# A change to a kernel

A Trainium2 kernel in raw Bass. Each change is traced through the code before it is run; then its result is given, and at the end why.

## The inputs

From the reference program:

~~~python
kernel_name = 'mk_macaron_d1_jaxref_r4_72dc9d'
~~~

The reference program's inputs, by name, type and shape:

~~~text
L0_attn_x: float32 [1, 4096, 256]
L0_attn_W_q: float32 [256, 1024]
L0_attn_W_k: float32 [256, 1024]
L0_attn_W_v: float32 [256, 1024]
L0_attn_W_gate: float32 [256, 1024]
L0_attn_b_gate: float32 [1024]
L0_attn_W_o: float32 [1024, 256]
L0_ffn_router_w: float32 [256, 8]
L0_ffn_router_b: float32 [8]
L0_ffn_w_c_fc: float32 [8, 256, 1024]
L0_ffn_b_c_fc: float32 [8, 1, 1024]
L0_ffn_w_gate: float32 [8, 256, 1024]
L0_ffn_b_gate: float32 [8, 1, 1024]
L0_ffn_w_c_proj: float32 [8, 1024, 256]
L0_ffn_b_c_proj: float32 [8, 1, 256]
~~~

## The kernel

This version passes the check below. Parts that the changes do not touch are left out, as marked.

~~~python
from contextlib import ExitStack
import concourse.bass as bass
from concourse import mybir
ALU = mybir.AluOpType
ACT = mybir.ActivationFunctionType
AX_X = mybir.AxisListType.X
F32 = mybir.dt.float32
F32R = mybir.dt.float32r
BF16 = mybir.dt.bfloat16
U32 = mybir.dt.uint32
P = 128
T = 4096
C = 256
KC = C // P
TILES = T // P
EPS = 1e-5
E = 8
TOPK = 2
HID = 1024
HJ = HID // P
CAP = int(1.2 * TOPK * T // E)
ROWS = E * CAP
PICKS = TOPK * TILES
SKIP = 1 << 17
BIG = 1e30
GROUPS = [(s, min(512, CAP - s)) for s in range(0, CAP, 512)]
GROUP_TILES = [[(o, min(P, n - o)) for o in range(0, n, P)] for _, n in GROUPS]
Y_TILES = sum(len(t) for t in GROUP_TILES)
NG = len(GROUPS)
UNITS = NG * HJ
HEADS = 16
DH = 64
# ... lines 33 to 41 stand in the diff
CONSTS = 7
ATT_CLEARS = 5
RING = 16
assert ROWS % CLEAR_ROWS == 0 and NG == 3 and Y_TILES % 2 == 0
class Steps:
    def __init__(self, eng, sem):
        self.eng, self.sem, self.base, self.n = eng, sem, 0, 0
    def after(self, ins):
        ins.then_inc(self.sem, 1)
        self.n += 1
        self.eng.wait_ge(self.sem, self.base + self.n)
# ... lines 53 to 59 left out
def macaron(nc, x_in, w_q, w_k, w_v, w_gate, b_gate, w_o, router_w, router_b,
            w_fc, b_fc, w_g, b_g, w_proj, b_proj, out):
    with ExitStack() as ctx:
        def sb(name, shape, dt=F32):
            return ctx.enter_context(nc.sbuf_tensor(name, shape, dt))
        def sem(name):
            return ctx.enter_context(nc.semaphore(name))
        expert_in = nc.dram_tensor("expert_in", (ROWS, C), F32, kind="Internal").ap()
        expert_out = nc.dram_tensor("expert_out", (ROWS, C), F32, kind="Internal").ap()
        x = sb("x", [P, TILES, C])
        wide = sb("wide", [P, 8192])
        temp = sb("temp", [P, 2048])
        rows = sb("rows", [P, 1024])
# ... lines 73 to 75 left out
        before = sb("before", [P, P], BF16)
        head_of = sb("head_of", [P, 2])
        limit = sb("limit", [P, HALF], BF16)
        rank = sb("rank", [P, E])
        router = sb("router", [P, KC, E])
        router_bias = sb("router_bias", [P, E])
        rstd = sb("rstd", [P, TILES])
        read_slot = sb("read_slot", [P, PICKS], U32)
        weight1 = sb("weight1", [P, TILES])
        weight2 = sb("weight2", [P, TILES])
# ... lines 86 to 88 left out
        stats = sb("stats", [P, TILES, 6])
# ... lines 90 to 92 left out
        state_sum = sb("state_sum", [P, P])
        long = sb("long", [1, E], U32)
        def part(t, at, *dims):
            n = 1
            for d in dims:
                n *= d
            v = t[:, at:at + n]
            names = "abc"[:len(dims)]
            if len(dims) == 1:
                return v
            return v.rearrange(f"p ({' '.join(names)}) -> p {' '.join(names)}",
                               **{names[i]: dims[i] for i in range(1, len(dims))})
        xn = part(wide, 0, TILES, C)
        raw_fc = part(wide, 0, KC, HID)
        raw_g = part(wide, 2048, KC, HID)
        raw_proj = part(wide, 4096, HJ, C)
        xg = [part(wide, 6144, 4, C), part(wide, 7168, 4, C)]
        got = part(wide, 0, RING, TOPK, C)
        g_sb = [part(temp, 0, 512), part(temp, 512, 512)]
        hg = [part(temp, 1024, 512), part(temp, 1536, 512)]
        y_sb = part(rows, 0, 2, C)
        y_bias = part(rows, 512, C)
        fc_hi, fc_lo, gw_hi, gw_lo = (part(halves, 2048 * i, KC, HID) for i in range(4))
        pr_hi, pr_lo = (part(halves, 2048 * i, HJ, C) for i in (4, 5))
        s_hi = [part(halves, 12288 + 8192 * i, HJ, 512) for i in range(2)]
# ... lines 118 to 137 stand in the diff
        qd = [part(wide, 5136, SUPER, P), part(wide, 5648, SUPER, P)]
        kd = part(wide, 6160, SUPER, P)
        prob = [part(wide, 6672, SUPER, P), part(wide, 7184, SUPER, P)]
        stats_now = part(wide, 7696, SUPER, 6)
        mean_now, var_now, rstd_now = (part(wide, 7720 + SUPER * i, SUPER) for i in range(3))
        kdt = part(temp, 0, SUPER, P)
        state_in = part(temp, 512, SUPER, P)
        state = part(temp, 1024, NPAIR, P)
        xna = part(rows, 0, SUPER, C)
        raw_w = [part(wide, 2048 * i, 2048) for i in range(4)] + [part(temp, 0, 2048)]
        wq, wk, wz, wv = ([part(halves, 4096 * i, KC, 1024), part(halves, 4096 * i + 2048, KC, 1024)]
                          for i in range(4))
        wo = [part(halves, 16384, NPAIR, C), part(halves, 18432, NPAIR, C)]
        xa = [part(halves, 20480, KC, SW), part(halves, 21504, KC, SW)]
        ot = [part(halves, 22528, NPAIR, SW), part(halves, 26624, NPAIR, SW)]
        got4 = part(halves, 30720, SUPER, TOPK, C).bitcast(F32)
        bank = [ctx.enter_context(nc.psum_tensor(f"bank{i}", [P, 512], F32)) for i in range(8)]
        x_loaded = [sem(f"x_loaded{i}") for i in range(4)]
# ... lines 156 to 159 left out
        cleared = sem("cleared")
        bias_turned, bias_set = sem("bias_turned"), sem("bias_set")
        stats_made, x_settled = sem("stats_made"), sem("x_settled")
        dve_steps = sem("dve_steps")
        act_steps = sem("act_steps")
        var_made = sem("var_made")
        std_made = sem("std_made")
        xn_made = sem("xn_made")
        xn_turned = sem("xn_turned")
        xnt_copied = sem("xnt_copied")
# ... lines 170 to 176 stand in the diff
        fc_staged = sem("fc_staged")
        proj_staged = sem("proj_staged")
        fc_hi_made, fc_split = sem("fc_hi_made"), sem("fc_split")
        proj_hi_made, proj_split = sem("proj_hi_made"), sem("proj_split")
        bias_loaded = sem("bias_loaded")
        xg_loaded = [sem("xg_loaded0"), sem("xg_loaded1")]
# ... lines 183 to 213 left out
        def has_last_group(eng, e):
            return eng.value_load(long[0:1, bass.ds(e, 1)], min_val=0, max_val=1)
# ... lines 216 to 220 left out
        def _(sp):
            sp.dma_start(router[:], router_w.rearrange("(a p) e -> p a e", p=P)).then_inc(small_loaded, 16)
            sp.dma_start(router_bias[:], router_b.rearrange("(a e) -> a e", a=1).to_broadcast([P, E])).then_inc(small_loaded, 16)
            sp.dma_start(rows[0:E * HJ, 0:P], b_fc.rearrange("e a (j p) -> (e a j) p", p=P)).then_inc(small_loaded, 16)
            sp.dma_start(rows[0:E * HJ, P:2 * P], b_g.rearrange("e a (j p) -> (e a j) p", p=P)).then_inc(small_loaded, 16)
            sp.dma_start(rows[0:NPAIR, 2 * P:3 * P], b_gate.rearrange("(j p) -> j p", p=P)).then_inc(small_loaded, 16)
            for i in range(4):
                n = TILES // 4
                sp.dma_start(x[:, i * n:(i + 1) * n, :],
                             x_in[0, i * n * P:(i + 1) * n * P, :].rearrange(tok, p=P)).then_inc(x_loaded[i], 16)
            sp.wait_ge(zero_made, 1)
            for at in range(0, ROWS, CLEAR):
                n = min(CLEAR, ROWS - at) // CLEAR_ROWS
                sp.dma_start(expert_in[at:at + n * CLEAR_ROWS, :].rearrange("(p a) c -> p (a c)", a=CLEAR_ROWS),
                             as_f32(halves[0:n, 0:CLEAR_ROWS * C])).then_inc(cleared, 16)
            def load_rows(r, e, n):
# ... lines 237 to 239 left out
                s, m = GROUPS[n]
                full = m // P
                at = e * CAP + s
                sp.dma_start(xg[buf][:, 0:full, :],
                             expert_in[bass.ds(at, full * P), :].rearrange(tok, p=P)).then_inc(xg_loaded[buf], 16)
                if m % P:
                    sp.dma_start(xg[buf][0:m % P, full, :],
                                 expert_in[bass.ds(at + full * P, m % P), :]).then_inc(xg_loaded[buf], 16)
# ... lines 248 to 254 left out
            def load_bias(r, e):
                sp.dma_start(y_bias, b_proj[e].to_broadcast([P, C])).then_inc(bias_loaded, 16)
            def store_y(r, e, t):
# ... lines 258 to 261 left out
                at = e * CAP + GROUPS[n][0] + o
                sp.dma_start(expert_out[bass.ds(at, m), :], y_sb[0:m, t % 2, :]).then_inc(y_stored[t % 2], 16)
# ... lines 264 to 268 left out
            def expert(r, e, last):
# ... lines 270 to 273 left out
                elif r == 0:
# ... lines 275 to 281 left out
                    load_rows(r, e + 1, 0)
                    load_rows(r, e + 1, 1)
                elif r == 0:
                    stage_attention(4, s_split, E * UNITS)
                for t in range(4, Y_TILES):
                    store_y(r, e, t)
# ... lines 288 to 294 stand in the diff
                sp.wait_ge(scattered[2], quarter)
                stage_proj(r, 0)
                sp.wait_ge(scattered[3], quarter)
                load_rows(r, 0, 0)
                load_rows(r, 0, 1)
                load_bias(r, 0)
# ... lines 301 to 303 left out
            with sp.Fori(0, TILES) as i:
                sp.wait_ge(combined, TILES + i + 1)
                sp.dma_start(out[0, bass.ds(i * P, P), :], x[:, bass.ds(i, 1), :].rearrange("p a c -> p (a c)")).then_inc(stored, 16)
            sp.wait_ge(stored, TILES * 16)
        @block.gpsimd
        def _(pool):
            steps = Steps(pool, pool_steps)
            steps.after(nc.gpsimd.memset(ident[:], 0.0))
            steps.after(nc.gpsimd.memset(causal[:], 1.0))
            steps.after(nc.gpsimd.memset(before[:], 1.0))
            steps.after(nc.gpsimd.memset(head_of[:], 1.0))
            nc.gpsimd.affine_select(out=ident[:], in_=ident[:], compare_op=ALU.not_equal, fill=1.0, base=0,
                                    pattern=[[-1, P]], channel_multiplier=1).then_inc(consts_made, 1)
            nc.gpsimd.affine_select(out=causal[:], in_=causal[:], compare_op=ALU.is_ge, fill=0.0, base=0,
                                    pattern=[[1, P]], channel_multiplier=-1).then_inc(consts_made, 1)
            nc.gpsimd.affine_select(out=before[:], in_=before[:], compare_op=ALU.is_gt, fill=0.0, base=0,
                                    pattern=[[1, P]], channel_multiplier=-1).then_inc(consts_made, 1)
            nc.gpsimd.affine_select(out=head_of[:, 0:1], in_=head_of[:, 0:1], compare_op=ALU.is_ge, fill=0.0,
                                    base=DH - 1, pattern=[[0, 1]], channel_multiplier=-1).then_inc(consts_made, 1)
            nc.gpsimd.affine_select(out=head_of[:, 1:2], in_=head_of[:, 1:2], compare_op=ALU.is_ge, fill=0.0,
                                    base=-DH, pattern=[[0, 1]], channel_multiplier=1).then_inc(consts_made, 1)
            nc.gpsimd.memset(limit[:], LIMIT).then_inc(consts_made, 1)
# ... lines 326 to 338 stand in the diff
                for i in range(TILES):
                    if i >= ring:
                        pool.wait_ge(combined, r * TILES + i - ring + 1)
                    for k in range(TOPK):
                        j = k * TILES + i
                        pool.indirect_dma_start(buffers[:, i % ring, k, :], None, expert_out,
                                                bass.IndirectOffsetOnAxis(ap=read_slot[:, j:j + 1], axis=0)
                                                ).then_inc(rows_got[i % ring], 16)
        @block.tensor
        def _(pe):
            pe.wait_ge(consts_made, CONSTS)
            pe.wait_ge(small_loaded, 16 * 5)
            for n, (k, at) in enumerate(((E * HJ, 0), (E * HJ, P), (NPAIR, 2 * P))):
                pe.transpose(bank[n][:, 0:k], rows[0:k, at:at + P], ident[0:k, 0:k]).then_inc(bias_turned, 1)
            def route(r):
                def turn_xn(s):
                    pe.wait_ge(xn_made, (r * NSUP + s + 1) * SUPER)
                    for kc in range(KC):
                        for b in range(SUPER):
# ... lines 358 to 363 stand in the diff
                        turn_xn(s + 1)
                    pe.wait_ge(xnt_copied, (r * NSUP + s + 1) * KC)
                    for b in range(SUPER):
                        i = s * SUPER + b
                        for kc in range(KC):
# ... lines 369 to 377 stand in the diff
                pe.wait_ge(xg_loaded[buf], [u * 48 + 16, u * 16 + 16, u * 48 + 48][n])
                pe.wait_ge(xt_split, u * NG + n)
                for kc in range(KC):
                    for i, (o, m) in enumerate(GROUP_TILES[n]):
                        t = pe.transpose(bank[6 + kc][:, o:o + m], xg[buf][0:m, i, kc * P:(kc + 1) * P],
                                         ident[0:m, 0:m])
                t.then_inc(xg_turned, 1)
            def up(r, e, n, js):
                u = r * E + e
                buf, w = n % 2, GROUPS[n][1]
# ... lines 388 to 391 left out
                for j in js:
# ... lines 393 to 396 left out
                    for at, hi_lo in ((0, (fc_hi, fc_lo)), (2, (gw_hi, gw_lo))):
                        ps = [(kc, a, v) for kc in range(KC) for a, v in passes(hi_lo, (xt_hi[buf], xt_lo[buf]))]
                        for i, (kc, a, v) in enumerate(ps):
                            m = pe.matmul(bank[at + b][:, 0:w], a[:, kc, j * P:(j + 1) * P], v[:, kc, 0:w],
                                          start=(i == 0), stop=(i == len(ps) - 1))
                    m.then_inc(up_done, 1)
            def down(r, e, n):
# ... lines 404 to 408 left out
                for i, (o, m) in enumerate(GROUP_TILES[n]):
# ... lines 410 to 414 left out
                    for k, (j, a, v) in enumerate(ps):
                        mm = pe.matmul(bank[4 + t % 2][0:m, 0:C], a[:, j, o:o + m], v[:, j, :],
                                       start=(k == 0), stop=(k == len(ps) - 1))
                    mm.then_inc(y_done, 1)
            def expert(r, e, last):
                first, second = range(HJ // 2), range(HJ // 2, HJ)
                up(r, e, 0, first)
                turn(r, e, 1)
                up(r, e, 0, second)
                up(r, e, 1, first)
# ... lines 425 to 439 left out
            def attention():
                def turn_x(s):
                    pe.wait_ge(xna_made, s * SUPER + SUPER)
                    for kc in range(KC):
                        for b in range(SUPER):
                            m = pe.transpose(bank[kc][:, b * P:(b + 1) * P], xna[:, b, kc * P:(kc + 1) * P], ident[:])
                    m.then_inc(xna_turned, 1)
                def project(at, w, g):
                    ps = [(kc, a, v) for kc in range(KC) for a, v in passes(w, xa)]
                    for i, (kc, a, v) in enumerate(ps):
                        m = pe.matmul(bank[at][:], a[:, kc, g * P:(g + 1) * P], v[:, kc, :],
# ... lines 451 to 457 left out
                def values(s):
                    for b in range(SUPER):
                        for half in range(2):
# ... lines 461 to 463 left out
                            ps = [(kc, a, v) for kc in range(KC) for a, v in passes(xa, wv)]
                            for i, (kc, a, v) in enumerate(ps):
                                m = pe.matmul(bank[5 + n % 2][:], a[:, kc, b * P:(b + 1) * P],
                                              v[:, kc, half * 512:(half + 1) * 512],
# ... lines 468 to 470 left out
                def scores(s, g):
                    G = s * NPAIR + g
                    pe.wait_ge(qk_made, G + 1)
                    for c in range(SUPER):
                        m = pe.transpose(bank[6][:, c * P:(c + 1) * P], kd[:, c, :], ident[:])
# ... lines 476 to 478 left out
                    for c in range(SUPER):
                        for h in range(2):
                            hp = slice(h * DH, (h + 1) * DH)
                            m = pe.matmul(bank[3 + h][:, c * P:(c + 1) * P], kd[hp, c, :], qd[g % 2][hp, c, :],
                                          start=True, stop=True)
                    m.then_inc(scores_done, 1)
                def additions(s, g):
# ... lines 486 to 489 left out
                    for c in range(SUPER):
                        m = pe.matmul(bank[7][:, c * P:(c + 1) * P], kdt[:, c, :], v_sb[:, c, g * P:(g + 1) * P],
                                      start=True, stop=True)
                    m.then_inc(kv_done, 1)
                def outputs(s, g):
# ... lines 495 to 498 left out
                    for c in range(SUPER):
                        pe.wait_ge(state_ready, G * SUPER + c + 1)
                        cols = slice(c * P, (c + 1) * P)
                        pe.matmul(bank[5][:, cols], state_in[:, c, :], qd[g % 2][:, c, :],
                                  start=True, stop=False, skip_group_check=True)
                        for h in range(2):
                            m = pe.matmul(bank[5][h * DH:(h + 1) * DH, cols],
# ... lines 506 to 508 left out
                def out_projection(s):
                    pe.wait_ge(ot_split, s * NPAIR + NPAIR)
                    for b in range(SUPER):
# ... lines 512 to 514 left out
                        for i, (g, a, v) in enumerate(ps):
                            m = pe.matmul(bank[3 + b % 2][:, 0:C], a[:, g, b * P:(b + 1) * P], v[:, g, :],
                                          start=(i == 0), stop=(i == len(ps) - 1))
                        m.then_inc(wo_done, 1)
                def supertile(s, last):
                    for g in range(NPAIR):
# ... lines 521 to 524 left out
                        scores(s, g)
# ... lines 526 to 533 left out
                    if not last:
                        pe.wait_ge(xa_split, (s + 1) * KC + KC)
# ... lines 536 to 545 left out
                pe.wait_ge(xa_split, KC)
# ... lines 547 to 549 left out
                with pe.Fori(0, NSUP - 1) as s:
                    supertile(s, False)
                supertile(NSUP - 1, True)
            for r in range(2):
                route(r)
                turn(r, 0, 0)
                pe.wait_ge(long_made, r + 1)
                with pe.Fori(0, E - 1) as e:
                    expert(r, e, False)
                expert(r, E - 1, True)
                if r == 0:
                    attention()
        @block.scalar
        def _(act):
# ... lines 564 to 578 stand in the diff
                at = (slice(None), k % 4 // 2, slice(k % 2 * 512, k % 2 * 512 + 512))
                copy(hi[at], raw[at]).then_inc(fc_hi_made, 1)
            def split_attention(n):
                w = (wq, wk, wz, wv, wo)[n]
                act.wait_ge(aw_staged[n], 16)
                copy(w[0].rearrange("p a n -> p (a n)"), raw_w[n]).then_inc(aw_hi_made, 1)
            def turned(r, e, n):
                w, buf = GROUPS[n][1], n % 2
                act.wait_ge(xg_turned, (r * E + e) * NG + n + 1)
                for kc in range(KC):
                    copy(xt_hi[buf][:, kc, 0:w], bank[6 + kc][:, 0:w]).then_inc(xt_hi_made, 1)
            def expert(r, e, last):
                u = r * E + e
                def gate(unit):
                    w, b, j = GROUPS[unit // HJ][1], unit % 2, unit % HJ
                    act.wait_ge(up_done, u * UNITS + unit + 1)
                    nc.scalar.activation(g_sb[b][:, 0:w], bank[2 + b][:, 0:w], ACT.Identity,
                                         bias=bias_now[:, j:j + 1]).then_inc(g_copied, 1)
                def silu(unit):
                    n, j, b = unit // HJ, unit % HJ, unit % 2
                    w = GROUPS[n][1]
# ... lines 600 to 628 left out
                elif r == 0:
                    split_attention(0)
                    split_attention(1)
            def attention():
# ... lines 633 to 635 left out
                def deviation4(s):
                    act.wait_ge(var4_made, s + 1)
                    nc.scalar.activation(rstd_now, rstd_now, ACT.Sqrt).then_inc(std4_made, 1)
                def split_x(s):
                    act.wait_ge(xna_turned, s + 1)
                    for kc in range(KC):
                        copy(xa[0][:, kc, :], bank[kc][:]).then_inc(xa_hi_made, 1)
                def log_decay(s, g, first=False):
                    G = s * NPAIR + g
                    act.wait_ge(z_done, G + 1)
                    if not first:
                        act.wait_ge(qk_made, G)
                    gate = far[:, :, :, 0:HALF]
                    z = bank[2][:].rearrange("p (a h n) -> p a h n", h=2, n=HALF)
# ... lines 650 to 659 left out
                def turned_keys(s, g):
                    act.wait_ge(k_turned, s * NPAIR + g + 1)
                    copy(kdt.rearrange("p a n -> p (a n)"), bank[6][:]).then_inc(kdt_copied, 1)
                def split_o(s, g):
                    act.wait_ge(o_done, s * NPAIR + g + 1)
                    copy(ot[0][:, g, :], bank[5][:]).then_inc(ot_hi_made, 1)
                def values(s):
                    for n in range(2 * SUPER):
                        act.wait_ge(v_done, s * 8 + n + 1)
                        copy(v_sb[:, n // 2, n % 2 * 512:n % 2 * 512 + 512], bank[5 + n % 2][:]).then_inc(v_copied, 1)
# ... lines 670 to 687 left out
                deviation4(0)
                split_x(0)
                log_decay(0, 0, first=True)
                decays(0, 0)
                values(0)
                with act.Fori(0, NSUP - 1) as s:
# ... lines 694 to 700 stand in the diff
                    split_fc(r * E, k)
                turned(r, 0, 0)
                act.wait_ge(long_made, r + 1)
                with act.Fori(0, E - 1) as e:
                    expert(r, e, False)
                expert(r, E - 1, True)
# ... lines 707 to 709 left out
        def _(dve):
# ... lines 711 to 715 left out
            for n, o in enumerate((bias_fc, bias_g, bias_gate)):
                dve.wait_ge(bias_turned, n + 1)
                steps.after(v.tensor_scalar(o[:], bank[n][:, 0:o.shape[1]], -1.0 if o is bias_gate else 1.0, None,
                                            ALU.mult))
            def tile_of(t, i):
                return t[:, bass.ds(i, 1), :].rearrange("p a c -> p (a c)")
            def tile_stats(i):
                return v.bn_stats(tile_of(stats, i), tile_of(x, i))
            def variance(halves_of, mean, var, out_):
                mean1, sq1, mean2, sq2 = (halves_of[:, :, n] for n in (1, 2, 4, 5))
                steps.after(v.tensor_tensor(out_, mean1, mean2, ALU.subtract))
                steps.after(v.tensor_tensor(out_, out_, out_, ALU.mult))
                steps.after(v.tensor_tensor(var, sq1, sq2, ALU.add))
                steps.after(v.tensor_scalar(var, var, 1.0 / C, EPS, ALU.mult, ALU.add))
# ... lines 730 to 783 stand in the diff
                steps.after(v.scalar_tensor_tensor(weight2[:], weight2[:], 0.5, weight1[:], ALU.mult, ALU.mult))
                steps.after(v.tensor_scalar(weight1[:], weight1[:], 0.5, None, ALU.mult))
            def split_fc(done, k):
                raw, hi, lo = ((raw_fc, fc_hi, fc_lo), (raw_g, gw_hi, gw_lo))[k // 4]
                at = (slice(None), k % 4 // 2, slice(k % 2 * 512, k % 2 * 512 + 512))
                dve.wait_ge(fc_hi_made, done + k + 1)
                v.tensor_tensor(lo[at], raw[at], as_f32(hi[at]), ALU.subtract).then_inc(fc_split, 1)
            def split_attention(n):
                w = (wq, wk, wz, wv, wo)[n]
                dve.wait_ge(aw_hi_made, n + 1)
                v.tensor_tensor(w[1].rearrange("p a n -> p (a n)"), raw_w[n],
                                as_f32(w[0].rearrange("p a n -> p (a n)")), ALU.subtract).then_inc(aw_split, 1)
            def turned(r, e, n):
                w, buf = GROUPS[n][1], n % 2
                for kc in range(KC):
                    dve.wait_ge(xt_hi_made, ((r * E + e) * NG + n) * KC + kc + 1)
                    i = v.tensor_tensor(xt_lo[buf][:, kc, 0:w], bank[6 + kc][:, 0:w],
                                        as_f32(xt_hi[buf][:, kc, 0:w]), ALU.subtract)
                i.then_inc(xt_split, 1)
            def expert(r, e, last):
                u = r * E + e
                def product(unit):
                    w, b, col = GROUPS[unit // HJ][1], unit % 2, e * HJ + unit % HJ
# ... lines 807 to 809 left out
                    v.scalar_tensor_tensor(hg[b][:, 0:w], bank[b][:, 0:w], bias_fc[:, bass.ds(col, 1)],
                                           g_sb[b][:, 0:w], ALU.add, ALU.mult).then_inc(hg_made, 1)
                def low(unit):
                    n, j, b = unit // HJ, unit % HJ, unit % 2
                    w, buf = GROUPS[n][1], n % 2
                    dve.wait_ge(s_hi_made, u * UNITS + unit + 1)
                    v.tensor_tensor(s_lo[buf][:, j, 0:w], hg[b][:, 0:w], as_f32(s_hi[buf][:, j, 0:w]),
                                    ALU.subtract).then_inc(s_split, 1)
                def project_low(k):
                    dve.wait_ge(proj_hi_made, u * 4 + k + 1)
                    at = (slice(None), slice(2 * k, 2 * k + 2), slice(None))
                    v.tensor_tensor(pr_lo[at], raw_proj[at], as_f32(pr_hi[at]), ALU.subtract).then_inc(proj_split, 1)
                def y_out(t):
# ... lines 823 to 826 left out
                    v.tensor_tensor(y_sb[0:m, t % 2, :], bank[4 + t % 2][0:m, 0:C], y_bias[0:m, :],
                                    ALU.add).then_inc(y_copied, 1)
                v.tensor_scalar(bias_now[:], bias_g[:, bass.ds(e * HJ, HJ)], 1.0, None, ALU.mult
# ... lines 830 to 860 left out
            def add_rows(r, i, got_rows):
                for k, w in enumerate((weight1, weight2)):
                    ins = v.scalar_tensor_tensor(tile_of(x, i), got_rows[:, k, :], w[:, bass.ds(i, 1)],
                                                 tile_of(x, i), ALU.mult, ALU.add)
                    if k == 0:
                        ins.then_inc(row1_added, 1)
                        dve.wait_ge(row1_added, r * TILES + i + 1)
                    else:
                        ins.then_inc(combined, 1)
            def combine_last():
                with dve.Fori(0, TILES // RING) as o:
                    for b in range(RING):
                        before = TILES // SUPER if b < SUPER else 0
                        dve.wait_ge(rows_got[b], (before + o + 1) * TOPK * 16)
                        add_rows(1, o * RING + b, got[:, b, :, :])
            def attention():
# ... lines 877 to 885 left out
                lower, upper = slice(0, HALF), slice(HALF, P)
                def combine(s, b):
                    dve.wait_ge(rows_got[b], (s + 1) * TOPK * 16)
                    add_rows(0, s * SUPER + b, got4[:, b, :, :])
                def statistics(s):
                    for b in range(SUPER):
# ... lines 892 to 894 left out
                        v.bn_stats(stats_now[:, b, :], tile_of(x, i)).then_inc(stats4_made, 1)
                    dve.wait_ge(stats4_made, s * SUPER + SUPER)
                    variance(stats_now, mean_now, var_now, rstd_now).then_inc(var4_made, 1)
                def normalise(s):
                    dve.wait_ge(std4_made, s + 1)
                    steps.after(v.reciprocal(rstd_now, rstd_now))
                    for b in range(SUPER):
                        v.tensor_scalar(xna[:, b, :], tile_of(x, s * SUPER + b), mean_now[:, b:b + 1],
                                        rstd_now[:, b:b + 1], ALU.subtract, ALU.mult).then_inc(xna_made, 1)
                def split_x(s):
                    for kc in range(KC):
                        dve.wait_ge(xa_hi_made, s * KC + kc + 1)
                        v.tensor_tensor(xa[1][:, kc, :], bank[kc][:], as_f32(xa[0][:, kc, :]),
                                        ALU.subtract).then_inc(xa_split, 1)
                def sum_logs(s, g):
                    dve.wait_ge(log_made, s * NPAIR + g + 1)
                    for c in range(SUPER):
                        for gates in (far[:, c, 0, HALF - 1::-1], far[:, c, 1, 0:HALF]):
                            ins = v.tensor_tensor_scan(gates, gates, limit[:], 0.0, ALU.add, ALU.min)
                    ins.then_inc(log_summed, 1)
                def scaled(s, g):
# ... lines 916 to 918 left out
                    v.tensor_tensor(carry[:, g % 2, 1:SUPER], near[:, 1:SUPER, 0, 0], near[:, 0:SUPER - 1, 1, HALF - 1],
                                    ALU.mult)
                    v.tensor_copy(leave[:, g % 2:g % 2 + 1], near[:, SUPER - 1, 1, HALF - 1:HALF])
                    dve.wait_ge(qk_done, G + 1)
                    bq, bk = (bank[n][:].rearrange("p (a n) -> p a n", n=P) for n in (0, 1))
                    first, second = (slice(None), slice(None), 0, slice(1, HALF + 1)), (slice(None), slice(None), 1, lower)
                    q = qd[g % 2]
                    for o, i, w, part_, at in ((q, bq, far, lower, first), (q, bq, near, upper, second),
                                               (kd, bk, near, lower, first), (kd, bk, far, upper, second)):
                        ins = v.tensor_tensor(o[:, :, part_], i[:, :, part_], w[at], ALU.mult)
                    ins.then_inc(qk_made, 1)
                def mask(s, g):
# ... lines 931 to 934 left out
                    for h in range(2):
                        sc = bank[3 + h][:].rearrange("p (a n) -> p a n", n=P)
                        v.tensor_tensor(prob[h][lower, :, :], sc[lower, :, :],
                                        causal[lower, :].unsqueeze(1).to_broadcast([HALF, SUPER, P]), ALU.mult)
                        ins = v.tensor_tensor(prob[h][upper, :, upper], sc[upper, :, upper],
                                              causal[upper, upper].unsqueeze(1).to_broadcast([HALF, SUPER, HALF]),
                                              ALU.mult)
                    ins.then_inc(prob_made, 1)
                def chain(s, g):
# ... lines 944 to 946 left out
                    for c in range(SUPER):
                        src = state[:, g, :] if c == 0 else state_sum[:]
                        two = "p (h n) -> p h n"
                        v.scalar_tensor_tensor(state_in[:, c, :].rearrange(two, h=2), src.rearrange(two, h=2),
                                               carry[:, g % 2, c:c + 1],
                                               head_of[:].unsqueeze(2).to_broadcast([P, 2, DH]),
                                               ALU.mult, ALU.mult).then_inc(state_ready, 1)
                        dve.wait_ge(state_ready, G * SUPER + c + 1)
                        steps.after(v.tensor_tensor(state_sum[:], bank[7][:, c * P:(c + 1) * P],
                                                    state_in[:, c, :], ALU.add))
                    v.tensor_scalar(state[:, g, :], state_sum[:], leave[:, g % 2:g % 2 + 1], None,
                                    ALU.mult).then_inc(state_kept, 1)
                    dve.wait_ge(state_kept, G + 1)
                def split_o(s, g):
                    dve.wait_ge(ot_hi_made, s * NPAIR + g + 1)
                    v.tensor_tensor(ot[1][:, g, :], bank[5][:], as_f32(ot[0][:, g, :]),
                                    ALU.subtract).then_inc(ot_split, 1)
                def add_output(s, b):
                    i = s * SUPER + b
                    dve.wait_ge(wo_done, i + 1)
                    v.tensor_tensor(tile_of(x, i), bank[3 + b % 2][:, 0:C], tile_of(x, i),
                                    ALU.add).then_inc(wo_added, 1)
                def supertile(s, last):
                    for g in range(NPAIR):
# ... lines 971 to 974 left out
                        if not last:
                            if 1 <= g <= SUPER:
                                combine(s + 1, g - 1)
                            elif g == SUPER + 1:
                                statistics(s + 1)
                            elif g == SUPER + 2:
# ... lines 981 to 998 left out
                    for b in range(SUPER):
# ... lines 1000 to 1002 left out
                        tile_stats(i).then_inc(stats_made, 1)
                for b in range(SUPER):
                    combine(0, b)
                statistics(0)
                normalise(0)
                split_x(0)
                sum_logs(0, 0)
# ... lines 1010 to 1021 stand in the diff
                turned(r, 0, 0)
                with dve.Fori(0, E - 1) as e:
                    expert(r, e, False)
                expert(r, E - 1, True)
                if r == 0:
                    attention()
# ... lines 1028 to 1045 left out
~~~

## The check

Each version is built for the chip and then run in the instruction-level simulator with its race detector on. The run must end, and the outputs must be finite and agree with the reference within bounds. A version can fail by a data race, a semaphore race, a deadlock, NaN or inf, wrong values, a read of memory that it has not written, or a refusal by the build. The simulator fills memory that was never written with NaN and refuses most reads of bytes that still belong to an earlier tile. The race detector takes semaphore waits and drains, with what follows from them, as order. Queue order serves between TensorE's matmuls and transposes, except in the row-tile case below; on another engine it does not order a compute instruction's write after an earlier compute instruction's read, whatever the distance. It also counts as data races, when nothing orders them, two engines on one PSUM bank and 32-partition quadrant, reads included; two matmuls from different row tiles of one tiling mode into one bank and quadrant; and two Pool instructions in which different Q7 cores both read or both write the same 16 partitions, the cores being counted from each operand's start partition. A wait on an engine's compute instruction covers its earlier compute instructions. Most reads of SBUF or PSUM bytes last written under another tensor's name are refused, padding included.

## Change 1, to the kernel above

~~~diff
--- before.py
+++ after.py
@@ -33,9 +33,12 @@
 NPAIR = HEADS * DH // P
 SUPER = 4
 NSUP = TILES // SUPER
+QUARTERS = 4
+QT = TILES // QUARTERS
 SW = SUPER * P
 HALF = P // 2
 LIMIT = 80.0
+BLOCKS = [(0, q * QT, QT) for q in range(QUARTERS)] + [(1, 0, TILES)]
 CLEAR_ROWS = 8
 CLEAR = CLEAR_ROWS * P
 CLEARS = -(-ROWS // CLEAR)
@@ -118,20 +121,20 @@
         s_lo = [part(halves, 16384 + 8192 * i, HJ, 512) for i in range(2)]
         xt_hi = [part(halves, 28672 + 2048 * i, KC, 512) for i in range(2)]
         xt_lo = [part(halves, 29696 + 2048 * i, KC, 512) for i in range(2)]
-        xnt = [part(temp, 0, KC, SW), part(temp, 1024, KC, SW)]
-        logits = part(temp, 512, TILES, E)
-        eq = part(temp, 768, TILES, E)
-        taken = part(temp, 1024, 512)
-        small = part(temp, 1536, 128)
-        hot = part(temp, 1664, 256).bitcast(BF16)
-        resume = part(temp, 0, 256).bitcast(BF16)
-        top1, top2 = small[:, 0:32], small[:, 32:64]
-        rank12 = small[:, 64:128]
-        pos = part(temp, 256, PICKS)
-        slot = part(temp, 320, PICKS)
-        over = part(temp, 384, PICKS)
-        ones = part(temp, 1984, P // 2).bitcast(BF16)
+        xnt = [part(rows, 0, KC, SW), part(temp, 0, KC, SW)]
+        taken = part(temp, 1024, 256)
+        hot = part(temp, 1280, 256).bitcast(BF16)
+        resume = part(temp, 1536, 128).bitcast(BF16)
+        logits = part(temp, 1664, QT, E)
+        chosen = part(temp, 1728, QT, E)
+        pos = part(temp, 1792, PICKS)
+        best = part(temp, 1856, PICKS)
         write_slot = part(temp, 1920, PICKS).bitcast(U32)
+        top = [part(temp, 1984, QT), part(temp, 1992, QT)]
+        given = [part(temp, 2000, E), part(temp, 2008, E)]
+        first_slot = part(temp, 2016, TILES)
+        ones = part(state_sum, 0, P // 2).bitcast(BF16)
+        over = part(state_sum, P // 2, TILES)
         v_sb = part(wide, 0, SUPER, HEADS * DH)
         near = part(wide, 4096, SUPER, 2 * (HALF + 1)).rearrange("p a (h n) -> p a h n", h=2)
         far = part(wide, 4616, SUPER, 2 * (HALF + 1)).rearrange("p a (h n) -> p a h n", h=2)
@@ -170,7 +173,7 @@
         logits_done = sem("logits_done")
         gap_made = sem("gap_made")
         exp_made = sem("exp_made")
-        hot_made = sem("hot_made")
+        hot_made = [sem("hot_made0"), sem("hot_made1")]
         counted, long_made = sem("counted"), sem("long_made")
         slots_made = sem("slots_made")
         scattered = [sem(f"scattered{i}") for i in range(4)]
@@ -288,7 +291,7 @@
                 if not last:
                     load_bias(r, e + 1)
             for r in range(2):
-                quarter = (r + 1) * TOPK * NSUP * 16
+                quarter = (r + 1) * TOPK * QT * 16
                 sp.wait_ge(scattered[0], quarter)
                 sp.wait_ge(scattered[1], quarter)
                 stage_fc(r, 0)
@@ -326,13 +329,16 @@
             nc.gpsimd.iota(rank[:], [[-1, E]], base=E, channel_multiplier=0,
                            allow_small_or_imprecise_dtypes=True).then_inc(consts_made, 1)
             for r in range(2):
-                pool.wait_ge(slots_made, r + 1)
-                if r == 0:
-                    pool.wait_ge(cleared, CLEARS * 16)
-                for k in range(PICKS):
-                    pool.indirect_dma_start(expert_in, bass.IndirectOffsetOnAxis(ap=write_slot[:, k:k + 1], axis=0),
-                                            xn[:, k % TILES, :], None, bounds_check=ROWS - 1,
-                                            oob_is_err=False).then_inc(scattered[k % TILES // NSUP], 16)
+                for n, (k, first, tiles) in enumerate(BLOCKS):
+                    pool.wait_ge(slots_made, r * len(BLOCKS) + n + 1)
+                    if r == 0 and n == 0:
+                        pool.wait_ge(cleared, CLEARS * 16)
+                    for i in range(first, first + tiles):
+                        j = k * TILES + i
+                        pool.indirect_dma_start(expert_in,
+                                                bass.IndirectOffsetOnAxis(ap=write_slot[:, j:j + 1], axis=0),
+                                                xn[:, i, :], None, bounds_check=ROWS - 1,
+                                                oob_is_err=False).then_inc(scattered[i // QT], 16)
                 for b in range(2):
                     pool.wait_ge(y_stored[b], (r + 1) * E * Y_TILES // 2 * 16)
                 ring, buffers = (SUPER, got4) if r == 0 else (RING, got)
@@ -358,6 +364,12 @@
                             m = pe.transpose(bank[6 * (s % 2) + kc][:, b * P:(b + 1) * P],
                                              xn[:, s * SUPER + b, kc * P:(kc + 1) * P], ident[:])
                     m.then_inc(xn_turned, 1)
+                def count(n):
+                    k, first, tiles = BLOCKS[n]
+                    cols = slice((k * TILES + first) * E, (k * TILES + first + tiles) * E)
+                    pe.wait_ge(hot_made[k], r * QUARTERS + (QUARTERS if k else n + 1))
+                    pe.matmul(bank[3][:, cols], before[:], hot[:, cols], start=True, stop=True)
+                    pe.matmul(bank[4][:, cols], ones, hot[:, cols], start=True, stop=True).then_inc(counted, 1)
                 turn_xn(0)
                 for s in range(NSUP):
                     if s + 1 < NSUP:
@@ -369,9 +381,10 @@
                             m = pe.matmul(bank[2][:, i * E:(i + 1) * E], xnt[s % 2][:, kc, b * P:(b + 1) * P],
                                           router[:, kc, :], start=(kc == 0), stop=(kc == KC - 1))
                     m.then_inc(logits_done, 1)
-                pe.wait_ge(hot_made, r + 1)
-                pe.matmul(bank[3][:], before[:], hot, start=True, stop=True)
-                pe.matmul(bank[4][:], ones, hot, start=True, stop=True).then_inc(counted, 1)
+                    if s and s % 2 == 0:
+                        count(s // 2 - 1)
+                count(QUARTERS - 1)
+                count(QUARTERS)
             def turn(r, e, n):
                 u = r * E + e
                 buf = n % 2
@@ -564,15 +577,20 @@
             def copy(o, i):
                 return nc.scalar.activation(o, i, ACT.Copy)
             steps = Steps(act, act_steps)
-            def deviation(n):
+            def deviation(n, tiles):
                 act.wait_ge(var_made, n)
-                nc.scalar.activation(rstd[:], rstd[:], ACT.Sqrt).then_inc(std_made, 1)
+                nc.scalar.activation(rstd[:, tiles], rstd[:, tiles], ACT.Sqrt).then_inc(std_made, 1)
             def route(r):
+                if r:
+                    deviation(QUARTERS + 1, slice(0, TILES))
                 for s in range(NSUP):
+                    if r == 0 and s % 2 == 0:
+                        for q in range(0 if s == 0 else s // 2 + 1, min(s // 2 + 2, QUARTERS)):
+                            deviation(q + 1, slice(q * QT, q * QT + QT))
                     act.wait_ge(xn_turned, r * NSUP + s + 1)
                     for kc in range(KC):
                         copy(xnt[s % 2][:, kc, :], bank[6 * (s % 2) + kc][:]).then_inc(xnt_copied, 1)
-                act.wait_ge(gap_made, r + 1)
+                act.wait_ge(gap_made, (r + 1) * QUARTERS)
                 nc.scalar.activation(weight2[:], weight2[:], ACT.Exp).then_inc(exp_made, 1)
             def split_fc(u, k):
                 raw, hi = ((raw_fc, fc_hi), (raw_g, gw_hi))[k // 4]
@@ -694,7 +712,6 @@
                     supertile(s, False)
                 supertile(NSUP - 1, True)
             for r in range(2):
-                deviation(r + 1)
                 route(r)
                 act.wait_ge(fc_staged, r * E * 32 + 32)
                 for k in range(8):
@@ -730,54 +747,96 @@
                 steps.after(v.tensor_tensor(mean, mean1, mean2, ALU.add))
                 steps.after(v.tensor_scalar(mean, mean, 0.5, None, ALU.mult))
                 return v.scalar_tensor_tensor(out_, out_, 0.25, var, ALU.mult, ALU.add)
-            def inverse_deviation(n):
-                dve.wait_ge(stats_made, n * TILES)
-                variance(stats, stats[:, :, 1], stats[:, :, 2], rstd[:]).then_inc(var_made, 1)
+            def inverse_deviation(n, tiles):
+                of = stats[:, tiles, :]
+                variance(of, of[:, :, 1], of[:, :, 2], rstd[:, tiles]).then_inc(var_made, 1)
                 dve.wait_ge(std_made, n)
-                steps.after(v.reciprocal(rstd[:], rstd[:]))
-            def over_experts(ap):
-                return ap.unsqueeze(2).to_broadcast([P, TILES, E])
-            def choose(r, scores, top, k):
-                steps.after(v.tensor_reduce(top, scores, AX_X, ALU.max))
-                steps.after(v.tensor_tensor(eq, scores, over_experts(top), ALU.is_equal))
-                steps.after(v.tensor_tensor(eq, eq, rank[:].unsqueeze(1).to_broadcast([P, TILES, E]), ALU.mult))
-                best = rank12[:, k * TILES:(k + 1) * TILES]
-                steps.after(v.tensor_reduce(best, eq, AX_X, ALU.max))
-                steps.after(v.tensor_tensor(eq, rank[:].unsqueeze(1).to_broadcast([P, TILES, E]),
-                                            over_experts(best), ALU.is_equal))
-                picks = hot.rearrange("p (e j) -> p j e", e=E)[:, k * TILES:(k + 1) * TILES, :]
-                return v.tensor_copy(picks, eq)
+                steps.after(v.reciprocal(rstd[:, tiles], rstd[:, tiles]))
+            def choose(of, k, q):
+                tiles = slice(q * QT, q * QT + QT)
+                wide_ = [P, QT, E]
+                ranks = rank[:].unsqueeze(1).to_broadcast(wide_)
+                t, found = top[k], best[:, k * TILES + q * QT:k * TILES + q * QT + QT]
+                steps.after(v.tensor_reduce(t, of, AX_X, ALU.max))
+                steps.after(v.tensor_tensor(chosen, of, t.unsqueeze(2).to_broadcast(wide_), ALU.is_equal))
+                steps.after(v.tensor_tensor(chosen, chosen, ranks, ALU.mult))
+                steps.after(v.tensor_reduce(found, chosen, AX_X, ALU.max))
+                steps.after(v.tensor_tensor(chosen, ranks, found.unsqueeze(2).to_broadcast(wide_), ALU.is_equal))
+                if k == 0:
+                    picks = hot[:, q * QT * E:(q + 1) * QT * E].rearrange("p (e j) -> p j e", e=E)
+                else:
+                    picks = hot[:, TILES * E:PICKS * E].rearrange("p (e j) -> p j e", e=E)[:, tiles, :]
+                v.tensor_copy(picks, chosen).then_inc(hot_made[k], 1)
+            def choices(r, q):
+                tiles = slice(q * QT, q * QT + QT)
+                of = logits
+                dve.wait_ge(logits_done, r * NSUP + 2 * q + 2)
+                steps.after(v.tensor_tensor(of, bank[2][:, q * QT * E:(q + 1) * QT * E].rearrange("p (i e) -> p i e", e=E),
+                                            router_bias[:].unsqueeze(1).to_broadcast([P, QT, E]), ALU.add))
+                choose(of, 0, q)
+                dve.wait_ge(hot_made[0], r * QUARTERS + q + 1)
+                steps.after(v.scalar_tensor_tensor(of, chosen, -BIG, of, ALU.mult, ALU.add))
+                choose(of, 1, q)
+                v.tensor_tensor(weight2[:, tiles], top[1], top[0], ALU.subtract).then_inc(gap_made, 1)
+                dve.wait_ge(gap_made, r * QUARTERS + q + 1)
+            def set_resume(tiles):
+                t = resume[:, 0:tiles * E]
+                steps.after(v.memset(t, 1.0))
+                steps.after(v.memset(t.rearrange("p (e j) -> p e j", e=E)[:, :, 0:1], 0.0))
+            def give_slots(r, n):
+                k, first, tiles = BLOCKS[n]
+                picks = slice(k * TILES + first, k * TILES + first + tiles)
+                cols = slice(picks.start * E, picks.stop * E)
+                t = taken[:, 0:tiles * E]
+                by_expert = t.rearrange("p (e j) -> p e j", e=E)
+                psum = [bank[i][:, cols].rearrange("p (e j) -> p e j", e=E) for i in (3, 4)]
+                ov, fs, at = over[:, 0:tiles], first_slot[:, 0:tiles], pos[:, picks]
+                dve.wait_ge(counted, r * len(BLOCKS) + n + 1)
+                steps.after(v.tensor_tensor_scan(t, resume[:, 0:tiles * E], bank[4][:, cols], 0.0, ALU.mult, ALU.add))
+                earlier, now = given[n % 2], given[(n + 1) % 2]
+                steps.after(v.tensor_tensor(now, earlier, by_expert[:, :, tiles - 1], ALU.add))
+                steps.after(v.tensor_tensor(by_expert, by_expert, psum[1], ALU.subtract))
+                steps.after(v.tensor_tensor(by_expert, by_expert, psum[0], ALU.add))
+                steps.after(v.tensor_tensor(by_expert, by_expert, earlier.unsqueeze(2).to_broadcast([P, E, tiles]),
+                                            ALU.add))
+                steps.after(v.tensor_tensor(t, t, hot[:, cols], ALU.mult))
+                steps.after(v.tensor_reduce(at, t.rearrange("p (e j) -> p j e", e=E), AX_X, ALU.add))
+                steps.after(v.tensor_scalar(fs, best[:, picks], -float(CAP), float(E * CAP), ALU.mult, ALU.add))
+                steps.after(v.tensor_scalar(ov, at, float(CAP), float(SKIP), ALU.is_ge, ALU.mult))
+                steps.after(v.tensor_tensor(ov, ov, fs, ALU.add))
+                v.tensor_tensor(write_slot[:, picks], ov, at, ALU.add).then_inc(slots_made, 1)
+                dve.wait_ge(slots_made, r * len(BLOCKS) + n + 1)
+                steps.after(v.tensor_scalar(ov, at, float(CAP - 1), None, ALU.min))
+                steps.after(v.tensor_tensor(read_slot[:, picks], ov, fs, ALU.add))
             def route(r):
-                for i in range(TILES):
-                    v.tensor_scalar(xn[:, i, :], x[:, i, :], stats[:, i, 1:2], rstd[:, i:i + 1],
-                                    ALU.subtract, ALU.mult).then_inc(xn_made, 1)
-                dve.wait_ge(logits_done, (r + 1) * NSUP)
-                steps.after(v.tensor_tensor(logits, bank[2][:, 0:TILES * E].rearrange("p (i e) -> p i e", e=E),
-                                            router_bias[:].unsqueeze(1).to_broadcast([P, TILES, E]), ALU.add))
-                steps.after(choose(r, logits, top1, 0))
-                flat = "p i e -> p (i e)"
+                def rows_of(q):
+                    if r == 0:
+                        dve.wait_ge(x_loaded[q], 16)
+                        for t in range(q * QT, (q + 1) * QT):
+                            v.bn_stats(stats[:, t, :], x[:, t, :]).then_inc(stats_made, 1)
+                        dve.wait_ge(stats_made, (q + 1) * QT)
+                        inverse_deviation(q + 1, slice(q * QT, (q + 1) * QT))
+                    elif q == 0:
+                        dve.wait_ge(stats_made, 2 * TILES)
+                        inverse_deviation(QUARTERS + 1, slice(0, TILES))
+                    for i in range(q * QT, (q + 1) * QT):
+                        v.tensor_scalar(xn[:, i, :], x[:, i, :], stats[:, i, 1:2], rstd[:, i:i + 1],
+                                        ALU.subtract, ALU.mult).then_inc(xn_made, 1)
+                rows_of(0)
                 steps.after(v.memset(ones, 1.0))
-                steps.after(v.scalar_tensor_tensor(logits.rearrange(flat), eq.rearrange(flat), -BIG,
-                                                   logits.rearrange(flat), ALU.mult, ALU.add))
-                choose(r, logits, top2, 1).then_inc(hot_made, 1)
-                v.tensor_tensor(weight2[:], top2, top1, ALU.subtract).then_inc(gap_made, 1)
-                steps.after(v.memset(resume, 1.0))
-                steps.after(v.memset(resume.rearrange("p (e j) -> p e j", e=E)[:, :, 0:1], 0.0))
-                dve.wait_ge(counted, r + 1)
-                steps.after(v.tensor_tensor_scan(taken, resume, bank[4][:], 0.0, ALU.mult, ALU.add))
-                v.tensor_scalar(long[:], taken[0:1, :].rearrange("p (e j) -> p e j", e=E)[:, :, PICKS - 1],
-                                float(GROUPS[-1][0]), None, ALU.is_gt).then_inc(long_made, 1)
+                steps.after(v.memset(given[0], 0.0))
+                set_resume(QT)
+                rows_of(1)
+                for q in range(QUARTERS):
+                    choices(r, q)
+                    if q + 2 < QUARTERS:
+                        rows_of(q + 2)
+                    give_slots(r, q)
+                set_resume(TILES)
+                give_slots(r, QUARTERS)
+                v.tensor_scalar(long[:], given[(QUARTERS + 1) % 2][0:1, :], float(GROUPS[-1][0]), None,
+                                ALU.is_gt).then_inc(long_made, 1)
                 dve.wait_ge(long_made, r + 1)
-                steps.after(v.tensor_tensor(taken, taken, bank[4][:], ALU.subtract))
-                steps.after(v.tensor_tensor(taken, taken, bank[3][:], ALU.add))
-                steps.after(v.tensor_tensor(taken, taken, hot, ALU.mult))
-                steps.after(v.tensor_reduce(pos, taken.rearrange("p (e j) -> p j e", e=E), AX_X, ALU.add))
-                steps.after(v.tensor_scalar(slot, rank12, -float(CAP), float(E * CAP), ALU.mult, ALU.add))
-                steps.after(v.tensor_scalar(over, pos, float(CAP), float(SKIP), ALU.is_ge, ALU.mult))
-                steps.after(v.tensor_tensor(over, over, slot, ALU.add))
-                v.tensor_tensor(write_slot[:], over, pos, ALU.add).then_inc(slots_made, 1)
-                steps.after(v.tensor_scalar(pos, pos, float(CAP - 1), None, ALU.min))
-                steps.after(v.tensor_tensor(read_slot[:], pos, slot, ALU.add))
                 dve.wait_ge(exp_made, r + 1)
                 steps.after(v.tensor_scalar(weight1[:], weight2[:], 1.0, None, ALU.add))
                 steps.after(v.reciprocal(weight1[:], weight1[:]))
@@ -1010,12 +1069,7 @@
                 scaled(0, 0)
                 steps.loop(0, NSUP - 1, NPAIR * SUPER + 7, lambda s: supertile(s, False))
                 supertile(NSUP - 1, True)
-            for i in range(4):
-                dve.wait_ge(x_loaded[i], 16)
-                for t in range(i * TILES // 4, (i + 1) * TILES // 4):
-                    v.bn_stats(stats[:, t, :], x[:, t, :]).then_inc(stats_made, 1)
             for r in range(2):
-                inverse_deviation(r + 1)
                 route(r)
                 for k in range(8):
                     split_fc(r * E * 8, k)
~~~

### Trace

1. The diff in order.
- Constants: `QUARTERS = 4`, `QT = 8`, `BLOCKS` = (0,0,8), (0,8,8), (0,16,8), (0,24,8), (1,0,32).
- Buffers: `xnt` moves to `rows` and `temp` 0..1024; the routing scratch is repacked in `temp` 1024..2048; `ones` and `over` move into `state_sum`.
- Semaphores: `hot_made` becomes two.
- SP: `quarter` uses `QT`.
- Pool: scatters go block by block, on `slots_made` r*5+n+1.
- PE: `count(n)` writes column slices of banks 3 and 4, interleaved with the logits matmuls into bank 2.
- ACT: `deviation` works on slices and is interleaved with the xnt copies.
- DVE: statistics, choices and slots are pipelined by quarter through `rows_of`, `choices` and `give_slots`.

2. Layout of `temp`, in floats: xnt[1] 0..1024, taken 1024..1280, hot 1280..1536 (512 bf16), resume 1536..1664 (256 bf16), logits 1664..1728, chosen 1728..1792, pos 1792..1856, best 1856..1920, write_slot 1920..1984, top 1984..2000, given 2000..2016, first_slot 2016..2048. Nothing overlaps and the end is exactly 2048. In `state_sum`, ones takes 0..64 and over 64..96 of 128.

3. Is `rows` free when ACT writes xnt[0] there? In round 0 it holds the biases, which PE transposes before `turn_xn(0)`. The copy waits `xn_turned`, and a wait on an engine's compute instruction covers its earlier compute instructions. At the other end, `load_bias` writes rows 512..1024 only after `scattered[3]`, which follows slots_made, counted and every logits matmul. Closed.

4. `quarter` = (r+1)*2*8*16. NSUP is also 8, so the value and `scattered[i // QT]` agree with the old count: 8 DMAs from k=0 and 8 from k=1. Closed.

5. Can the pipeline deadlock? In round 0, ACT at s=0 runs deviations 1 and 2, at s=2 deviation 3, at s=4 `range(3, 4)` gives deviation 4, and at s=6 `range(4, 4)` is empty. Deviation 3 needs `rows_of(2)`, which follows `choices(0)`, which needs logits_done 2, available from s=0 and s=1. PE's `count(0)` falls after s=2 and needs `choices(0)` only. `give_slots(0)` needs counted 1, which PE reaches without `rows_of(3)`. Deviation 4 needs `rows_of(3)` after `choices(1)` (logits_done 4, s=3). `count(3)` and `count(4)` follow s=7 and need `choices(3)`. Round 1 uses deviation 5 and var_made 5. No cycle.

6. Values: hot is stored (e j) within each block, and the scan with `resume` restarts per expert. `given` alternates and carries totals; block 4 reads given[0] and writes given[1], and `long` reads given[(4+1)%2] = given[1]. Pick order, k-major then tile, is as before. `start=True` on a new column slice clears bits and not data, as the Trainium skill's PSUM page states, so earlier columns of banks 3 and 4 survive. Values look right.

7. Bank 2: does PE write it while DVE reads it? Formerly DVE read the logits in bank 2 only after all NSUP logits. Now `choices(r, q)` waits `logits_done, r * NSUP + 2 * q + 2` and reads `bank[2][:, q * QT * E:(q + 1) * QT * E]`, while PE goes on to s = 2q+2 and writes other columns of the same bank on all 128 partitions. The check counts two engines on one bank and quadrant whatever the columns, and the PSUM page says that disjoint columns still collide.

8. Is there an indirect order for that pair? Round 0, q=0: logits of s=2 wait xnt_copied 6; ACT's copies for s=2 follow deviation(3), which follows `rows_of(2)`, which DVE issues after the waited bank read of `choices(0)`. Ordered. q=1: s=4 sits behind deviation(4), hence behind `rows_of(3)` and `choices(1)`. Ordered. q=2: s=6 has no deviation. Its xn tiles 24..27 come from `rows_of(3)`, which DVE runs before `choices(2)`. PE at s=6 waits only xn_made 32 for `turn_xn(7)` and xnt_copied 14, neither of which depends on `choices(2)`; `count(2)`, which would, comes after the s=6 matmuls. So after logits_done 6, DVE's add reads bank 2 while PE may write it. Nothing orders the two.

9. Round 1 is looser: ACT has only deviation(5), ahead of the loop. `rows_of(1)` precedes `choices(1, 0)`, so tiles 8..15 are ready and PE's s=2 logits meet DVE's read of bank 2 after logits_done 8+2. The same holds for s=4 with q=1.

10. Banks 3 and 4: `count(n)` for n = 1..3 waits hot_made[0] n+1, raised in `choices(n)`, after `give_slots(n-1)` finished its bank reads with step waits. Ordered. `count(4)` waits hot_made[1] >= 4, raised in `choices(3)`, before `give_slots(3)`. On PE it follows `count(3)` directly, and `give_slots(3)` waits only counted 4, then scans `bank[4]` and adds `psum[0]` from bank 3. PE's matmuls for block 4 into columns 256..512 of the same banks are unordered with those reads. A second conflict of the same kind, in both rounds.

11. DVE neighbours: `tensor_copy(picks, chosen)` for k=0 is waited through hot_made[0]; for k=1 the gap_made wait covers it before chosen or top is rewritten. `write_slot` is waited through slots_made before ov is rewritten. Pool DMAs read disjoint write_slot columns, and xn tiles that DVE has already written. Each of the new DVE instructions has at most one PSUM tensor input. These close.

12. Weighing: no hang, no bad value and no refusal was found. The PE writes against DVE reads in bank 2 (round 0, s=6 against `choices(2)`) and in banks 3 and 4 (`count(4)` against `give_slots(3)`) lack any ordering path, on every schedule. The bank 2 pair is met first. The forecast is a data race by PSUM bank conflict.

Verdict before the run: it fails with a data race (chance of passing: 4 in 100).

### Result

The version failed with a data race.

~~~text
PsumBankConflict: PSUM bank conflict (core 0): DVE READ(bank2) and the earlier PE WRITE(bank2) both use PSUM bank 2, partitions 0-31, and nothing orders them: the earlier instruction is PE instruction #124 and engine DVE is only synchronized with PE instructions through #111.
Prior Instruction I-1482 :  PE Matmult out=[dt.float32@bank2_set+208:[[512, 128], [1, 8]]] in=[dt.float32@router_set:[[16, 128], [1, 8]], dt.float32@rows_set+256:[[1024, 128], [1, 128]]] start_tensor_calc=True stop_tensor_calc=False tile_size=(128, 128) tile_position=(0, 0) 
Current Instruction I-7264 : DVE TensorTensor wait:S[logits_done]>=6 out=[dt.float32@temp_set+1664:[[2048, 128], [1, 64]]] in=[dt.float32@bank2_set+128:[[512, 128], [1, 64]], dt.float32@router_bias_set:[[8, 128], [0, 8], [1, 8]]] op=AluOpType.add  update:S[dve_steps]++1
~~~

## Trying a fix

Step 8 found it: the DVE read at `bank2_set+128`, waiting `logits_done` >= 6, is `choices(0, 2)`; PE #124 writes column 208, tile 26, at s = 6, beyond #111. Neighbouring quarters need separate banks; bank 5 is idle in routing. Step 10's `count(4)` needs `give_slots(3)` finished.

~~~diff
--- before.py
+++ after.py
@@ -369,4 +369,6 @@
                     cols = slice((k * TILES + first) * E, (k * TILES + first + tiles) * E)
                     pe.wait_ge(hot_made[k], r * QUARTERS + (QUARTERS if k else n + 1))
+                    if k:
+                        pe.wait_ge(slots_made, r * len(BLOCKS) + n)
                     pe.matmul(bank[3][:, cols], before[:], hot[:, cols], start=True, stop=True)
                     pe.matmul(bank[4][:, cols], ones, hot[:, cols], start=True, stop=True).then_inc(counted, 1)
@@ -379,5 +381,5 @@
                         i = s * SUPER + b
                         for kc in range(KC):
-                            m = pe.matmul(bank[2][:, i * E:(i + 1) * E], xnt[s % 2][:, kc, b * P:(b + 1) * P],
+                            m = pe.matmul(bank[2 + 3 * (i // QT % 2)][:, i * E:(i + 1) * E], xnt[s % 2][:, kc, b * P:(b + 1) * P],
                                           router[:, kc, :], start=(kc == 0), stop=(kc == KC - 1))
                     m.then_inc(logits_done, 1)
@@ -772,5 +774,5 @@
                 of = logits
                 dve.wait_ge(logits_done, r * NSUP + 2 * q + 2)
-                steps.after(v.tensor_tensor(of, bank[2][:, q * QT * E:(q + 1) * QT * E].rearrange("p (i e) -> p i e", e=E),
+                steps.after(v.tensor_tensor(of, bank[2 + 3 * (q % 2)][:, q * QT * E:(q + 1) * QT * E].rearrange("p (i e) -> p i e", e=E),
                                             router_bias[:].unsqueeze(1).to_broadcast([P, QT, E]), ALU.add))
                 choose(of, 0, q)
~~~

PE reuses the bank of quarter q at s = 2q + 4, behind `count(q)`, whose `hot_made[0]` wait follows the DVE read. `count(4)` now waits `slots_made` r*5 + 4, raised after `give_slots(3)` has read banks 3 and 4; that needs only `count(3)`, so no cycle arises. Bank 5's attention readers finish before the last output projection. The remaining risk is an unseen overlap in the repacked buffers or a left-out line, which the early stop hid. Chance of passing: 83 in 100.

The patched version passed the check.

The run confirms that the build passes with all three hunks; none was tested alone, and the patched version was not run on a chip. The patch cures the bank conflict and keeps the pipeline by quarter. It gives up the overlap of `count(4)` with `give_slots(3)`.

## Why change 1 failed

The deciding rule, from the check and the Trainium skill's PSUM page, is that two engines on one bank and 32-partition quadrant conflict when nothing orders them, whatever the columns. Before the change, DVE read the logits in bank 2 only after `dve.wait_ge(logits_done, (r + 1) * NSUP)`, when no logits matmul of the round was left.

A chip can be harmed too: the page measures a PE write against a VectorE read in one bank and quadrant as `PSUM_COLLISION`, with mostly wrong reads, when the accesses overlap in time.

The trace in hindsight. The forecast was right, for the right cause. Step 8 decided it. Step 3 is false in one figure: "`load_bias` writes rows 512..1024" should be 512..768, since `y_bias` is `part(rows, 512, C)` with C = 256; its conclusion is unaffected. The first result settles the round 0, q=2 pair. It does not settle steps 9 and 10, the round 1 conflicts and the conflict in banks 3 and 4; these follow from the code. The patched version puts neighbouring quarters in separate banks, orders the reuse of each bank and orders `count(4)` after `give_slots(3)`, and it passed, but no run showed these conflicts failing.

To carry over. When a read of a PSUM bank is moved from after all matmuls to between them, trace for each part whether the next matmuls into that bank and the same 32-partition quadrants, at any columns, wait on the read; check the last trips, where the indirect waits can run out.
